# A change to a kernel

A Trainium2 kernel in raw Bass. Each change is traced through the code before it is run; then its result is given, and at the end why.

## The kernel

This version passes the check below. Parts that the changes do not touch are left out, as marked.

~~~python
from contextlib import ExitStack
import concourse.bass as bass
from concourse import mybir
ALU = mybir.AluOpType
ACT = mybir.ActivationFunctionType
# ... lines 6 to 11 stand in the diff
WS = 16.0
MAGIC = 12582912.0
EPS = 1e-5
QMAX = 127.0
BIG = 1e30
def flamingo(nc, x, ctx_seq, g_xattn, g_ffn,
             w_ref, b_ref, w_attn, b_attn, w_proj, b_proj,
             clip_x, clip_down, w_gate, w_up, w_down,
             w_q, b_q, w_k, b_k, w_v, b_v, w_o, b_o,
             gate_w, gate_b, w1, b1, w2, b2, out):
    B, T, D = x.shape
    TC = ctx_seq.shape[1]
    NT = B * T
    H = 16
    DH = D // H
    KC = D // P
    NTILE = -(-NT // P)
    LAST = NT - (NTILE - 1) * P
    FULL = NTILE - 1
    S0 = T + TC
    NI = w_gate.shape[0]
    NIB = -(-NI // P)
    LASTI = NI - (NIB - 1) * P
    E = w1.shape[0]
    DF = w1.shape[2]
    FC = DF // P
    CH = -(-TC // 3)
    CSZ = [CH, (TC - CH) // 2, (TC - CH) // 2]
    COFF = [0, CSZ[0], CSZ[0] + CSZ[1]]
    KROWS = 4 * DH
    IROW = 96
    KX = IROW + H
    SCALE = DH ** -0.5 / (WS * WS)
    CTX_BIAS = -2.0
    VW = DH + 1
    HM = H // 2
    HG = 4
    VS = 32
    GW = HG * VS
    WIDE0 = 512
    TT = [(t * P, P if t < FULL else LAST) for t in range(NTILE)]
    xf = x.rearrange("b t d -> (b t) d")
    of = out.rearrange("b t d -> (b t) d")
    q_dram = nc.dram_tensor("q_scratch", (H, 2, DH, NT), F16, kind="Internal").ap()
    sk_dram = nc.dram_tensor("own_key_scratch", (H, DH, 2, NT), F16, kind="Internal").ap()
    k_dram = [nc.dram_tensor(f"k{l}_scratch", (B, H, DH, 2, TC), F16, kind="Internal").ap() for l in range(2)]
    v1_dram = nc.dram_tensor("v1_scratch", (B, CH, 3 * H * VW), F32, kind="Internal").ap()
    top = ExitStack()
    with top:
        def sb(name, shape, dt=F32, es=top):
            return es.enter_context(nc.sbuf_tensor(name, shape, dt))
        def sem(name):
            return top.enter_context(nc.semaphore(name))
        PS = top.enter_context(nc.psum_tensor("PS", [P, 8, 512], F32))
        wide = [PS[:, 2 * w:2 * w + 2, :].rearrange("p a n -> p (a n)") for w in range(4)]
        sm_bank = [PS[:, 0, :], PS[:, 1, :]]
        st_bank = [PS[:, 2, :], PS[:, 3, :]]
        pv_bank = [PS[:, 4, :], PS[:, 5, :]]
        misc = [PS[:, 5, :], PS[:, 6, :], PS[:, 7, :]]
        xr = sb("xr", [P, NTILE, D])
        xn = sb("xn", [P, NTILE, D])
        xT = sb("xT", [P, 2 * KC, NT], F16)
        xTh, xTl = xT[:, 0:KC, :], xT[:, KC:2 * KC, :]
        ident = sb("ident", [P, P])
        ones = sb("ones", [P, P])
        stats = sb("stats", [P, NTILE, 6])
        mv = sb("mv", [P, NTILE, 2])
        veps = sb("veps", [P, NTILE])
        rstd = sb("rstd", [P, NTILE])
        mhalf = sb("mhalf", [P, NTILE])
        gts = sb("gts", [P, 4])
        tg = sb("tg", [P, 4])
        tgs = sb("tgs", [P, 4])
        clips = sb("clips", [P, 2])
        clipt = sb("clipt", [P, 2])
        bcol = sb("bcol", [P, 5, 2])
        brow = sb("brow", [P, 3, D])
        bpr = sb("bpr", [P, 2, D])
# ... lines 90 to 92 left out
        wph = sb("wph", [P, 2, KC, D], F16)
        wpl = sb("wpl", [P, 2, KC, D], F16)
        w1k = sb("w1k", [P, 4, KC, D], F16)
        w1kh, w1kl = w1k[:, 0:2], w1k[:, 2:4]
        aT = sb("aT", [P, 2 * KC, NT], F16)
# ... lines 98 to 105 left out
        def region(start, end):
            at = [start]
            def put(name, shape, dt=F32):
# ... lines 109 to 111 left out
                t = nc.alloc_sbuf_tensor_at(name, shape, dt, offset=at[0])
# ... lines 113 to 116 left out
        WE0 = 98272
# ... lines 118 to 189 left out
        def transpose_rows(pe, n, kc, k=None):
# ... lines 191 to 229 left out
        KSa = in_all("KS", [P, 2, H, S0], F16)
        KS = [KSa[0:KX, p] for p in range(2)]
        QS = [in_all(f"QS{p}", [KX, H, T], F16) for p in range(2)]
        aall = aallw[0:T]
        mx = [in_all(f"mx{p}", [T, H]) for p in range(2)]
        delta = in_all("delta", [H, H], F16)
        rdens = [in_all(f"rden{p}", [T, H]) for p in range(2)]
        pvs = in_all("pvs", [GW, H // HG * T])
        PT = nc.alloc_sbuf_tensor_at("PT", [P, 4, H, T], F32, offset=124576)
        Vc = [in_first(f"Vc{p}", [CH, 3, H, VS]) for p in range(2)]
        qh = in_first("qh", [P, KC, NT], F16)
        ql = in_first("ql", [P, KC, NT], F16)
# ... lines 242 to 247 left out
        qh1, ql1 = (xna[:, m * NT:(m + 1) * NT].bitcast(F16).rearrange("p (k n) -> p k n", k=KC) for m in range(2))
# ... lines 249 to 252 left out
        kc_ = [[r[:, :, :].rearrange("p a d -> p (a d)")[:, p * 2 * TC:(p + 1) * 2 * TC].bitcast(F16).rearrange(
            "p (k s t) -> p k s t", s=2, k=KC) for p in range(2)] for r in (ru, rd_)]
        kfree = nc.alloc_sbuf_tensor_at("block_weights", [P, 2 * KC * NI + NIB * D], F16, offset=201856)
        b1raw = nc.alloc_sbuf_tensor_at("b1raw", [E * FC, P], F32, offset=210560)
# ... lines 257 to 266 left out
        cTh = [in_first(f"cTh{p}", [P, KC, TC], F16) for p in range(2)]
        cTl = [in_first(f"cTl{p}", [P, KC, TC], F16) for p in range(2)]
# ... lines 269 to 272 left out
        wah = in_first("wah", [P, KC, 3 * D], F16)
        wal = in_first("wal", [P, KC, 3 * D], F16)
        wrh = in_first("wrh", [P, KC, D], F16)
        wrl = in_first("wrl", [P, KC, D], F16)
        wvh = in_first("wvh", [P, KC, 2, D], F16)
        wvl = in_first("wvl", [P, KC, 2, D], F16)
# ... lines 279 to 283 left out
        r_l1.append(PTf[:, 3, 0:KC * D].rearrange("p (k n) -> p k n", k=KC))
# ... lines 285 to 461 left out
        def dve_norm(dve, j, o, bsum):
# ... lines 463 to 467 left out
            nc.vector.tensor_tensor(aall[:, bass.ds(2 * j + o, 1), :].rearrange("p a (h d) -> p (a h) d", h=H),
# ... lines 469 to 474 left out
        def sp_ctx(sp, j, o):
            p = o % 2
            b = 2 * j + o
            src = ctx_seq[bass.ds(b, 1), :, :].rearrange("a t d -> (a t) d")
# ... lines 479 to 488 left out
        def sp_keys_out(sp, j, o, l):
            p = o % 2
            for mb in range(KC):
                sp.dma_start(k_dram[l][bass.ds(2 * j + o, 1), mb * HM:(mb + 1) * HM, :, :, :].rearrange(
                    "b h d s t -> (b h d) (s t)"), kc_[l][p][:, mb, :, :].rearrange("p s t -> p (s t)")
                    ).then_inc(s_kw[l][p], 16)
        def sp_queries_in(sp, j, o, mb):
            hs = slice(mb * HM, (mb + 1) * HM)
            src = q_dram[hs, :, :, bass.ds((2 * j + o) * T, T)].rearrange("h a d t -> (a d) h t")
            for s_ in range(2):
                sp.dma_start(QS[o % 2][s_:KROWS:2, hs, :], src).then_inc(s_ks[o % 2][mb], 16)
        def sp_keys_in(sp, j, o, hs, dst, dram, own, done):
            b = 2 * j + o
            if own:
                src = dram[hs, :, :, bass.ds(b * T, T)].rearrange("h d s t -> (d s) h t")
            else:
                src = dram[bass.ds(b, 1), hs].rearrange("b h d s t -> (d s) (b h) t")
# ... lines 506 to 517 left out
        with nc.Block() as block:
            @block.sync
            def _(sp):
# ... lines 521 to 555 left out
                def round0(j, u, ctx, keys, nxt):
# ... lines 557 to 570 left out
                    if nxt:
                        sp.wait_ge(s_mf, n0 + (NW0 if keys else 2) + 1)
                        sp.dma_start(v1_dram[bass.ds(2 * j + u + 1, 1)].rearrange("b p n -> (b p) n"),
# ... lines 574 to 591 left out
            def _(pool):
# ... lines 593 to 616 left out
                def own_values(b, p):
                    nc.gpsimd.tensor_copy(VSB[p][:, :, 0:VW], Vs[:, bass.ds(b, 1), :, :].rearrange("p a h v -> p (a h) v")
# ... lines 619 to 640 left out
            def _(act):
# ... lines 642 to 705 left out
                def round0(j, u, keys, nxt, weights=False):
                    nh0 = MISC0 + MISCR * (2 * j + u)
                    for t in range(16):
                        act_exp(act, j, u, t, 0, 0)
                        if weights and 4 <= t < 4 + NIB + KC // 2:
# ... lines 711 to 728 left out
            def _(pe):
# ... lines 730 to 749 left out
                for n in range(2):
                    pe.wait_ge(s_wf, 8 + n - 3)
                    for i in range(2):
                        for kc in range(KC):
                            for ob in range(KC):
                                o0 = 512 * i + kc * D + ob * P
                                last = nc.tensor.transpose(wide[(8 + n) % 4][:, o0:o0 + P],
# ... lines 757 to 787 left out
                def round0(j, u, keys, nxt, first=False, weights=False):
# ... lines 789 to 791 left out
                    for t in range(16):
# ... lines 793 to 808 left out
                        if weights and t >= 9:
# ... lines 810 to 814 left out
                    if weights:
# ... lines 816 to 826 left out
            def _(dve):
# ... lines 828 to 929 left out
                for k, (m, kc, ibs) in enumerate(WPIECES):
                    dve.wait_ge(s_ft, k + 1)
                    if m < 2:
                        c0, c1 = ibs[0] * P, min(NI, (ibs[-1] + 1) * P)
                        last = nc.vector.tensor_scalar((wgT, wuT)[m][:, kc, c0:c1], misc[k % 3][:, 0:c1 - c0], -MAGIC,
# ... lines 935 to 956 left out
        def pe_attT(pe, kc, name):
            pe_free(pe, name)
            for b in range(B):
                o0 = 512 * (b // 4) + (b % 4) * T
                last = nc.tensor.transpose(W(name)[:, o0:o0 + T], aall[:, b, kc * P:(kc + 1) * P], ident[0:T, 0:T])
# ... lines 962 to 971 left out
        def pe_out_proj(pe, l, names):
            for t, (t0, tn) in enumerate(TT):
                if t % 4 == 0:
                    pe_free(pe, names[t // 4])
                o0 = (t % 4) * D
                for kc in range(KC):
                    last = split3(pe, W(names[t // 4])[0:tn, o0:o0 + D], aTh[:, kc, t0:t0 + tn],
# ... lines 979 to 983 left out
        def dve_residual(dve, names, scalar):
            for name, rows, t0, t1 in tile_groups(*names):
                dve.wait_ge(s_wd, U[name] + 1)
                o0 = (t0 % 4) * D
                ins = nc.vector.scalar_tensor_tensor(
                    out=xr[0:rows, t0:t1, :], in0=W(name)[0:rows, o0:o0 + (t1 - t0) * D].rearrange(
# ... lines 990 to 1017 left out
        hq = in_ffn("hq", [P, NIB, NT], F16)
# ... lines 1019 to 1028 left out
        with nc.Block() as block:
            @block.gpsimd
            def _(pool):
                pool_rstd(pool, 1)
            @block.scalar
            def _(act):
# ... lines 1035 to 1050 left out
            def _(pe):
# ... lines 1052 to 1090 left out
            @block.vector
            def _(dve):
                def link(ins):
                    ins.then_inc(s_dve, 1)
                    step[0] += 1
                    dve.wait_ge(s_dve, step[0])
                link(nc.vector.memset(small[:, :], 0.0))
                dve.wait_ge(s_b1t, 1)
                nc.vector.tensor_scalar(b1c[:, :, :].rearrange("p e f -> p (e f)"), b1T, WS, None, ALU.mult)
                for kc in range(KC):
                    dve_attT(dve, kc, f"a{kc}")
                for k in range(KC):
                    last = nc.vector.tensor_scalar(dgd[:, k, :], ident[:, :], wm[:, 2 * NIB + k:2 * NIB + k + 1], None,
                                                   ALU.mult)
                last.then_inc(s_fm, 1)
                dve_residual(dve, ("p0", "p1"), tgs[:, 0:1])
                layernorm_stats(dve)
                layernorm_rows(dve, 1)
                dve.wait_ge(s_xn, 2 * NTILE)
                nc.vector.tensor_reduce(small[:, 2:3], xn[:, :, :], XY, ALU.max, apply_absolute_value=True
                                        ).then_inc(s_am, 1)
                dve.wait_ge(s_wd, U["sd"] + 1)
                nc.vector.tensor_copy(sdb[:, :], W("sd")[:, 0:D]).then_inc(s_wf, 1)
                dve_max_bcast(dve, "xm", "xb", clipt[:, 0:1], 4)
                link(nc.vector.tensor_scalar(xn[:, :, :], xn[:, :, :], small[:, 5:6], MAGIC, ALU.mult, ALU.add))
                nc.vector.tensor_scalar(xn[:, :, :], xn[:, :, :], MAGIC + QMAX, MAGIC - QMAX - 1.0, ALU.min, ALU.max
                                        ).then_inc(s_xq, 1)
                nc.vector.tensor_scalar(fac[:, 0:2, :].rearrange("p m i -> p (m i)"), wm[:, 0:2 * NIB], small[:, 4:5],
                                        None, ALU.mult).then_inc(s_sc, 1)
                dve.wait_ge(s_sc, 1)
                for kc in range(KC):
                    dve.wait_ge(s_wd, U[f"x{kc}"] + 1)
                    nc.vector.tensor_scalar(xTh[:, kc, :], W(f"x{kc}")[:, 0:NT], -MAGIC, None, ALU.add).then_inc(s_wf, 1)
                link(nc.vector.memset(hmx[:, :], 0.0))
                for ib in range(NIB + 1):
                    if ib < NIB:
                        n = P if ib < NIB - 1 else LASTI
                        dve.wait_ge(s_th, ib + 1)
                        dve.wait_ge(s_wd, U[f"up{ib}"] + 1)
                        nc.vector.scalar_tensor_tensor(out=hid[0:n, ib, :], in0=W(f"up{ib}")[0:n, 0:NT],
                                                       scalar=fac[0:n, 1, ib:ib + 1], in1=th[ib % 2][0:n, :],
                                                       op0=ALU.mult, op1=ALU.mult).then_inc(s_wf, 2)
                    if ib > 0:
                        i = ib - 1
                        n = P if i < NIB - 1 else LASTI
                        dve.wait_ge(s_wf, U[f"up{i}"] + 1)
                        ins = nc.vector.tensor_reduce(hmx[0:n, i:i + 1], hid[0:n, i, :], X, ALU.max,
                                                      apply_absolute_value=True)
                link(ins)
                nc.vector.tensor_reduce(small[:, 2:3], hmx[:, :], X, ALU.max).then_inc(s_am, 1)
                dve_max_bcast(dve, "hm", "hb", clipt[:, 1:2], 6)
                for ib in range(NIB):
                    n = P if ib < NIB - 1 else LASTI
                    link(nc.vector.tensor_scalar(hid[0:n, ib, :], hid[0:n, ib, :], small[0:n, 7:8], MAGIC,
                                                 ALU.mult, ALU.add))
                    nc.vector.tensor_scalar(hid[0:n, ib, :], hid[0:n, ib, :], MAGIC + QMAX, MAGIC - QMAX - 1.0,
                                            ALU.min, ALU.max).then_inc(s_hq, 1)
                link(nc.vector.tensor_scalar(sdb[:, :], sdb[:, :], small[:, 6:7], tg[:, 2:3], ALU.mult, ALU.mult))
                for name, rows, t0, t1 in tile_groups("y0", "y1"):
                    dve.wait_ge(s_wd, U[name] + 1)
                    o0 = (t0 % 4) * D
                    ins = nc.vector.tensor_tensor(
                        xn[0:rows, t0:t1, :], W(name)[0:rows, o0:o0 + (t1 - t0) * D].rearrange("p (t d) -> p t d", d=D),
                        sdb[0:rows, :].unsqueeze(1).to_broadcast([rows, t1 - t0, D]), ALU.mult)
                    if t1 in (4, NTILE):
                        ins.then_inc(s_wf, 1)
                        dve.wait_ge(s_wf, U[name] + 1)
                    else:
                        link(ins)
                    link(nc.vector.tensor_tensor(xr[0:rows, t0:t1, :], xr[0:rows, t0:t1, :], xn[0:rows, t0:t1, :],
                                                 ALU.add))
        SMN, STN, NBN = H * B, 16 * B, B
        SMH1 = [2, 1, 2, 2, 1, 2, 2, 1, 2, 1, 0, 0]
        NSTEP1 = 10
        PVT1 = (5, 8, 11)
        HIT1 = (5, 8)
        PVL1 = 1
        NTURN1 = 4
# ... lines 1169 to 1174 stand in the diff
        assert 143776 + 3 * H * VW * 4 <= WE0 + 3 * 8 * KC * DF
        b2p = w1k[:, :, :, :].rearrange("p a k n -> p (a k n)")
        s_ws = [sem(f"expert_step_staged{p}") for p in range(2)]
        s_whi = sem("expert_high_halves_made")
        s_wlo = sem("expert_low_halves_made")
        s_vz = sem("second_values_cleared")
        NWS = 2 * E
        LATE = 2 * (E - 3)
        s_wx = [sem(f"late_step_staged{k}") for k in range(3)]
        s_b2 = sem("second_biases_split")
        c16 = wph[:, 0, :, :].rearrange("p k n -> p (k n)")
        tri, all1, id16, k2 = (c16[:, m * P:(m + 1) * P] for m in range(4))
        c32 = wpl[:, 0, :, :].rearrange("p k n -> p (k n)").bitcast(F32)
        NS = (2 * NT + E * (P - 1)) // P
        NP_ = 2 * NTILE
        iob = c32[:, 0:P]
        ioa = c32[:, P:P + NS]
        ioam = c32[:, P + NS:P + 2 * NS]
        padi = c32[:, P + 2 * NS:P + 2 * NS + 1]
        rsel = c32[:, P + 2 * NS + 1:P + 2 * NS + 2]
        tok = c32[:, P + 2 * NS + 2:P + 2 * NS + 2 + NTILE]
        s_cr = sem("routing_constants_made")
        def pool_step_load(pool, n):
            if n == 2:
                pool.wait_ge(s_b2, 1)
            elif n > 2:
                pool.wait_ge(s_wlo, n - 2)
            if n == 0:
                pool.dma_start(stg[0][0:2, :], b2.rearrange("e n -> (e n)").partition_broadcast(2)
                               ).then_inc(s_ws[0], 16)
            else:
                e = E - 1 - (n - 1) // 2
                if n % 2 == 1:
                    src, dst = w1[e].rearrange("(k p) n -> p k n", p=P), stg[1].rearrange("p (k n) -> p k n", k=KC)
                else:
                    src, dst = w2[e].rearrange("(f p) n -> p f n", p=P), stg[0].rearrange("p (f n) -> p f n", f=FC)
                pool.dma_start(dst, src).then_inc(s_ws[n % 2], 16)
        def pool_biases_low(pool):
            pool.wait_ge(s_whi, 1)
            nc.gpsimd.tensor_scalar(b2p[0:2, :], b2p[0:2, :], rsel[0:2, :], None, ALU.mult).then_inc(s_cr, 1)
            pool.wait_ge(s_cr, 3)
            nc.gpsimd.tensor_tensor(b2p[0:2, :], stg[0][0:2, :], b2p[0:2, :], ALU.subtract).then_inc(s_b2, 1)
        def act_step_part(act, e, m, full, q):
            if q == 0:
                act.wait_ge(s_ws[(m + 1) % 2], 16 * full)
            cs = slice(q * KC * DF // 2, (q + 1) * KC * DF // 2)
            ins = nc.scalar.activation(WE[:, bass.ds(e, 1), 2 * m, cs].rearrange("p a n -> p (a n)"),
                                       stg[(m + 1) % 2][:, cs], ACT.Copy, scale=WS)
            if q == 1:
                ins.then_inc(s_whi, 1)
        def dve_step_low(dve, e, m, n, raw):
            dve.wait_ge(s_whi, n + 1)
            dve.sem_inc(s_lb, 1)
            hi, lo = (WE[:, bass.ds(e, 1), 2 * m + r, :].rearrange("p a n -> p (a n)") for r in range(2))
            nc.vector.scalar_tensor_tensor(out=lo, in0=raw, scalar=WS, in1=hi, op0=ALU.mult,
                                           op1=ALU.subtract).then_inc(s_wlo, 1)
        def step_of(n):
            return E - 1 - (n - 1) // 2, (n - 1) % 2
        def late_raw(n):
            if n in (LATE, LATE + 1):
                return stg[n % 2], s_ws[n % 2], 16 * (n // 2 + 1)
            if n >= LATE + 5:
                return stg[(n - LATE - 5) % 2], s_ws[(n - LATE - 5) % 2], 16 * (LATE // 2 + 2)
            k = n - LATE - 2
            raw = WE[:, 0, 2 * k:2 * k + 2, :].rearrange("p a n -> p (a n)").bitcast(F32) if k < 2 else \
                aallw[:, :, :].rearrange("p b d -> p (b d)")
            return raw, s_wx[k], 16
        def pool_late_load(pool, n):
            raw, loaded, _ = late_raw(n)
            if n == LATE + 1:
                pool.wait_ge(s_wlo, LATE - 1)
            elif n == LATE + 4:
                pool.wait_ge(s_wd, U["o_a1"] + 1)
            elif n >= LATE + 5:
                pool.wait_ge(s_wlo, n - 5)
            e, m = step_of(n)
            if m == 0:
                pool.dma_start(raw.rearrange("p (k n) -> p k n", k=KC), w1[e].rearrange("(k p) n -> p k n", p=P)
# ... lines 1253 to 1264 left out
        with nc.Block() as block:
            @block.sync
            def _(sp):
# ... lines 1268 to 1278 left out
                def round1(j, u, keys, nxt):
                    p = u % 2
                    i = 2 * j + u
                    if nxt:
                        sp.wait_ge(s_vc[p], j + 1)
                        sp.dma_start(vst[:, :, :].rearrange("p a v -> p (a v)"),
                                     v1_dram[bass.ds(i + 1, 1)].rearrange("b p n -> (b p) n")).then_inc(s_vl, 16)
# ... lines 1286 to 1296 left out
            def _(pool):
# ... lines 1298 to 1303 left out
                nc.gpsimd.iota(ioa, pattern=[[1, NS]], base=0, channel_multiplier=0,
                               allow_small_or_imprecise_dtypes=True)
                nc.gpsimd.iota(ioam, pattern=[[1, NS]], base=int(MAGIC), channel_multiplier=0,
# ... lines 1307 to 1315 left out
                nc.gpsimd.memset(k2, WS)
# ... lines 1317 to 1320 left out
                nc.gpsimd.affine_select(out=k2, in_=k2, compare_op=ALU.is_ge, fill=0.0, base=1, pattern=[[0, P]],
                                        channel_multiplier=-1).then_inc(s_cr, 1)
                pool.wait_ge(s_wd, U["q1"] + 1)
                nc.gpsimd.memset(b2p, 0.0)
# ... lines 1325 to 1334 left out
            def _(act):
# ... lines 1336 to 1341 left out
                nc.scalar.activation(b2p[0:2, :], stg[0][0:2, :], ACT.Copy, scale=WS)
# ... lines 1343 to 1364 left out
            def _(pe):
# ... lines 1366 to 1375 left out
                for _ in range(46):
# ... lines 1377 to 1380 left out
                def round1(j, o, first, nxt):
                    h = 0
                    for t in range(NST1):
# ... lines 1384 to 1390 left out
                        if nxt:
                            for _ in range(SMH1[t]):
# ... lines 1393 to 1406 left out
            def _(dve):
# ... lines 1408 to 1429 left out
        in_moe = region(86368, WE0)
        hh, hl = ([in_moe(f"{n}{q}", [P, FC, P], F16) for q in range(2)] for n in ("hidden_high", "hidden_low"))
        xg = [in_moe(f"gathered{q}", [P, 2, D], F16) for q in range(3)]
        idx = in_moe("slot_tokens", [P, NS], I32)
        csl = in_moe("slot_shares", [P, NS])
        em = in_moe("tile_experts", [1, NS], I32)
        ew = in_moe("tile_weights_ready", [1, NS], I32)
        low = in_moe("low", [P, E, E])
        xhl = nc.alloc_sbuf_tensor_at("xhl", [P, NTILE, 2, D], F16, offset=86368)
        zrow = nc.alloc_sbuf_tensor_at("zrow", [P, 2, D], F16, offset=86368 + NTILE * 4 * D)
# ... lines 1440 to 1443 left out
        OA = xTa[:, NP_ * P:NP_ * P + NP_ * 3 * NS].rearrange("p (i j a) -> p i j a", i=NP_, j=3)
        in_aT = [0]
        def over_aT(n, dt):
# ... lines 1447 to 1450 left out
            return v.bitcast(dt) if dt != F16 else v
        ysb = [over_aT(D, F32) for _ in range(2)]
        xgT = [over_aT(2 * KC * P, F16).rearrange("p (l k n) -> p l k n", l=2, k=KC) for _ in range(2)]
# ... lines 1454 to 1456 left out
        slot, tmag, tneg, brem, cpr = (over_aT(NP_, F32) for _ in range(5))
        chi = over_aT(NP_, F16)
        val = over_aT(NP_ * 3, F32).rearrange("p (i j) -> p i j", i=NP_)
        both = over_aT(NTILE * E, F16)
# ... lines 1461 to 1464 left out
        kt, st, emf = bprf[:, 0:E], bprf[:, E:2 * E], bprf[0:1, 2 * E:2 * E + NS]
        stp = brp[:, 0:E * E].rearrange("p (a b) -> p a b", a=E)
        ohp = brp[:, 0:NP_ * NS].rearrange("p (i a) -> p i a", i=NP_)
        emp = brp[:, NP_ * NS:NP_ * NS + NS * E].rearrange("p (a b) -> p a b", a=NS)
        ezp = brp[:, NP_ * NS + NS * E:NP_ * NS + NS * E + NS]
        x_dram = nc.dram_tensor("rows_scratch", (NT + P, 2 * D), F16, kind="Internal").ap()
        WB = [PS[:, 2 * q:2 * q + 2, :].rearrange("p a (f n) -> p (a f) n", n=P) for q in range(2)]
        YB_ = [PS[:, 4 + q, 0:D] for q in range(2)]
        TB_ = [PS[:, 6 + l, 0:D].rearrange("p (k n) -> p k n", k=KC) for l in range(2)]
        pfx = PS[:, 6, 0:(NTILE + 1) * E].rearrange("p (t e) -> p t e", e=E)
        sls = PS[:, 7, 0:3 * NS].rearrange("p (j a) -> p j a", j=3)
# ... lines 1476 to 1505 left out
        with nc.Block() as block:
            @block.sync
            def _(sp):
# ... lines 1509 to 1524 left out
            def _(pool):
# ... lines 1526 to 1530 left out
                for n in range(LATE + 1, LATE + 6):
# ... lines 1532 to 1537 left out
                pool_late_load(pool, LATE + 6)
                def gather(a):
                    nc.gpsimd.indirect_dma_start(
                        out=xg[a % 3][:, :, :].rearrange("p l d -> p (l d)"), out_offset=None, in_=x_dram[:, :],
                        in_offset=bass.IndirectOffsetOnAxis(ap=idx[:, a:a + 1], axis=0)).then_inc(s_xg[a % 3], 16)
# ... lines 1543 to 1547 left out
                for a in range(NS):
                    if a + 3 < NS:
# ... lines 1550 to 1554 left out
                    nc.gpsimd.indirect_dma_start(
                        out=of[:, :], out_offset=bass.IndirectOffsetOnAxis(ap=idx[:, a:a + 1], axis=0),
                        in_=ysb[a % 2], in_offset=None, bounds_check=NT - 1, oob_is_err=False, compute_op=ALU.add
                        ).then_inc(s_out, 16)
                pool.wait_ge(s_out, 16 * NS)
            @block.scalar
            def _(act):
                def act_step(act, n):
                    raw, loaded, count = late_raw(n)
                    act.wait_ge(loaded, count)
                    if n >= LATE + 5:
                        act.wait_ge(s_wlo, n - 3)
                    e, m = step_of(n)
                    nc.scalar.activation(WE[:, e, 2 * m, :], raw, ACT.Copy, scale=WS).then_inc(s_whi, 1)
                for kc in range(KC):
                    act_attT(act, kc, f"o_a{kc}")
                for n in range(LATE, LATE + 3):
                    act_step(act, n)
                for i, (t0, t1) in enumerate(((0, 4), (4, NTILE))):
                    act.wait_ge(s_xn, 3 * NTILE + t1)
                    nc.scalar.activation(xhl[:, t0:t1, 0, :], xn[:, t0:t1, :], ACT.Copy).then_inc(s_xh, 1)
                act.wait_ge(s_wd, U["m_x0"] + 1)
                nc.scalar.activation(xT32[:, 0, :], W("m_x0")[:, 0:NT], ACT.Copy).then_inc(s_xa, 1)
                act_step(act, LATE + 3)
                act.wait_ge(s_lg, 1)
                nc.scalar.activation(sc[:, :, :], lg[:, :, :], ACT.Exp).then_inc(s_ex, 1)
                for n in range(LATE + 4, LATE + 7):
                    act_step(act, n)
                def turned(a):
                    act.wait_ge(s_tT, a + 1)
                    if a >= 2:
                        act.wait_ge(s_hd, 2 * (a - 1))
                    nc.scalar.activation(xgT[a % 2][:, 0], TB_[0], ACT.Copy).then_inc(s_th, 1)
                def highs(a, i):
                    act.wait_ge(s_r, 2 * a + i + 1)
                    if a >= 2 and i == 0:
                        act.wait_ge(s_yd, a - 1)
                    fs = slice(i * HF, (i + 1) * HF)
                    nc.scalar.activation(hh[a % 2][:, fs, :], rr[a % 2][:, fs, :], ACT.Relu).then_inc(s_hh, 1)
                def share_out(a):
                    act.wait_ge(s_yd, a + 1)
                    if a >= 2:
                        act.wait_ge(s_out, 16 * (a - 1))
                    nc.scalar.activation(ysb[a % 2], YB_[a % 2], ACT.Identity, scale=csl[:, a:a + 1], bias=0.0
                                         ).then_inc(s_ys, 1)
                turned(0)
                turned(1)
                act.wait_ge(s_cs, 1)
                for a in range(NS):
                    for i in range(2):
                        highs(a, i)
                    if a > 0:
                        share_out(a - 1)
                    if a + 2 < NS:
                        turned(a + 2)
                share_out(NS - 1)
            @block.tensor
            def _(pe):
                for kc in range(KC):
                    pe_attT(pe, kc, f"o_a{kc}")
                pe.wait_ge(s_wf, U["o_a1"] + 1)
                pe_out_proj(pe, 1, ("o_p0", "o_p1"))
                for kc in range(KC):
                    pe_free(pe, f"m_x{kc}")
                    transpose_rows(pe, U[f"m_x{kc}"], kc, 3)
                pe.wait_ge(s_xa, 1)
                pe.wait_ge(s_xd, 1)
                pe.wait_ge(s_wf, U["o_p1"] + 1)
                for t, (t0, tn) in enumerate(TT):
                    for kc in range(KC):
                        last = nc.tensor.matmul(W("rt")[0:tn, t * E:(t + 1) * E], xT32[:, kc, t0:t0 + tn],
                                                gwr[:, kc, :], start=(kc == 0), stop=(kc == KC - 1))
                last.then_inc(s_lgd, 1)
                pe.wait_ge(s_cr, 2)
                pe.wait_ge(s_mk, 1)
                nc.tensor.matmul(PS[:, 6, 0:NTILE * E], tri, both, start=True, stop=False, skip_group_check=True)
                for t in range(NTILE):
                    n = NTILE - t
                    last = nc.tensor.matmul(pfx[:, t + 1:, :], all1,
                                            both[:, t * E:(t + 1) * E].unsqueeze(1).to_broadcast([P, n, E]),
                                            start=False, stop=(t == NTILE - 1), skip_group_check=True)
                last.then_inc(s_pf, 1)
                for i in range(NP_):
                    if i % NTILE == 0:
                        pe.wait_ge(s_oh, i // NTILE + 1)
                    last = nc.tensor.matmul(PS[:, 7, 0:3 * NS], OB[:, i, :], OA[:, i].rearrange("p j a -> p (j a)"),
                                            start=(i == 0), stop=(i == NP_ - 1))
                last.then_inc(s_sl, 1)
                def turn(a):
                    pe.wait_ge(s_xg[a % 3], 16 * (a // 3 + 1))
                    if a >= 1:
                        pe.wait_ge(s_th, a)
                        pe.wait_ge(s_tl, a)
                    for l in range(2):
                        for kc in range(KC):
# ... lines 1650 to 1658 stand in the diff
                        pe.wait_ge(s_r, 2 * (a - 1))
                    pe.wait_ge(s_wlo, ready)
                    for f in range(FC):
# ... lines 1662 to 1707 stand in the diff
                    ins.then_inc(s_dve, 1)
                    step[0] += 1
                    dve.wait_ge(s_dve, step[0])
                def dve_step(dve, n):
                    dve_step_low(dve, *step_of(n), n, late_raw(n)[0])
                dve_bias_in(dve, 1)
                for kc in range(KC):
                    dve_attT(dve, kc, f"o_a{kc}")
                dve_step(dve, LATE)
                dve_residual(dve, ("o_p0", "o_p1"), tgs[:, 1:2])
                dve.sem_inc(s_rs, 1)
                layernorm_stats(dve)
                layernorm_rows(dve, 3)
                link(nc.vector.memset(lg[:, :, :], 0.0))
                dve.wait_ge(s_wd, U["m_x1"] + 1)
                nc.vector.tensor_copy(xT32[:, 1, :], W("m_x1")[:, 0:NT]).then_inc(s_xd, 1)
                for n in range(LATE + 1, LATE + 3):
                    dve_step(dve, n)
                dve.wait_ge(s_lgd, 1)
                for rows, t0, t1 in ((P, 0, FULL), (LAST, FULL, NTILE)):
                    ins = nc.vector.tensor_tensor(
                        lg[0:rows, t0:t1, :], W("rt")[0:rows, t0 * E:t1 * E].rearrange("p (t e) -> p t e", e=E),
                        gbr[0:rows, :].unsqueeze(1).to_broadcast([rows, t1 - t0, E]), ALU.add)
                link(ins)
                bc = [P, NTILE, E]
                link(nc.vector.tensor_reduce(red[:, :], lg[:, :, :], X, ALU.max))
                nc.vector.tensor_tensor(lg[:, :, :], lg[:, :, :], red[:, :].unsqueeze(2).to_broadcast(bc),
                                        ALU.subtract).then_inc(s_lg, 1)
                b4 = [P, NTILE, E, E]
                other, own = sc[:, :, :].unsqueeze(2).to_broadcast(b4), sc[:, :, :].unsqueeze(3).to_broadcast(b4)
                dve.wait_ge(s_ex, 1)
                link(nc.vector.tensor_reduce(red[:, :], sc[:, :, :], X, ALU.add))
                link(nc.vector.reciprocal(red[:, :], red[:, :]))
                link(nc.vector.tensor_tensor(sc[:, :, :], sc[:, :, :], red[:, :].unsqueeze(2).to_broadcast(bc), ALU.mult))
                nc.vector.tensor_tensor(cmp_, other, own, ALU.is_gt)
                link(nc.vector.tensor_tensor(eqq, other, own, ALU.is_equal))
                dve.wait_ge(s_low, 2)
                link(nc.vector.tensor_tensor(eqq, eqq, low[:, :, :].unsqueeze(1).to_broadcast(b4), ALU.mult))
                link(nc.vector.tensor_tensor(cmp_, cmp_, eqq, ALU.add))
                link(nc.vector.tensor_reduce(rk[:, :, :], cmp_, X, ALU.add))
                nc.vector.memset(rk[LAST:2 * LAST, FULL, :], float(E + 1))
                link(nc.vector.memset(rk[2 * LAST:P, FULL, :], float(E + 1)))
                nc.vector.tensor_scalar(both, rk[:, :, :].rearrange("p t e -> p (t e)"), 2.0, None, ALU.is_lt
                                        ).then_inc(s_mk, 1)
                b5 = [P, 2, NTILE, E]
                for r in range(2):
                    ins = nc.vector.tensor_scalar(pair[:, r], rk[:, :, :], float(r), None, ALU.is_equal)
                link(ins)
                link(nc.vector.tensor_tensor(prod, pair, sc[:, :, :].unsqueeze(1).to_broadcast(b5), ALU.mult))
                link(nc.vector.tensor_reduce(cpr.rearrange("p (r t) -> p r t", r=2), prod, X, ALU.add))
                link(nc.vector.tensor_scalar(cpr, cpr, tg[:, 3:4], 16384.0, ALU.mult, ALU.mult))
                link(nc.vector.tensor_copy(chi, cpr))
                for r in range(2):
                    nc.vector.tensor_copy(val[:, r * NTILE:(r + 1) * NTILE, 0], tok)
                nc.vector.tensor_copy(val[:, :, 1], chi)
                link(nc.vector.tensor_tensor(val[:, :, 2], cpr, chi, ALU.subtract))
                dve.wait_ge(s_pf, 1)
                link(nc.vector.tensor_scalar(kt, pfx[:, NTILE, :], (P - 1) / 2.0, 1.0 / P, ALU.add, ALU.mult))
                link(nc.vector.tensor_scalar(kt, kt, MAGIC, None, ALU.add))
                link(nc.vector.scalar_tensor_tensor(
                    out=stp, in0=kt.unsqueeze(1).to_broadcast([P, E, E]), scalar=-MAGIC,
                    in1=low[:, :, :].rearrange("p a b -> p b a"), op0=ALU.add, op1=ALU.mult))
                link(nc.vector.tensor_reduce(st, stp, X, ALU.add))
                link(nc.vector.scalar_tensor_tensor(
                    out=spos, in0=st.unsqueeze(1).to_broadcast(bc), scalar=float(P), in1=pfx[:, 0:NTILE, :],
                    op0=ALU.mult, op1=ALU.add))
                link(nc.vector.tensor_tensor(prod, pair, spos.unsqueeze(1).to_broadcast(b5), ALU.mult))
                link(nc.vector.tensor_reduce(slot.rearrange("p (r t) -> p r t", r=2), prod, X, ALU.add))
                s2 = slot.rearrange("p (r t) -> p r t", r=2)
                nc.vector.memset(s2[LAST:2 * LAST, :, FULL], -1.0)
                link(nc.vector.memset(s2[2 * LAST:P, :, FULL], -1.0))
                link(nc.vector.tensor_scalar(tmag, slot, -(P - 1) / 2.0, 1.0 / P, ALU.add, ALU.mult))
                link(nc.vector.tensor_scalar(tmag, tmag, MAGIC, None, ALU.add))
                link(nc.vector.tensor_scalar(tneg, tmag, -MAGIC, -float(P), ALU.add, ALU.mult))
                nc.vector.tensor_tensor(brem, slot, tneg, ALU.add)
                link(nc.vector.tensor_tensor(ohp, tmag.unsqueeze(2).to_broadcast([P, NP_, NS]),
                                             ioam.unsqueeze(1).to_broadcast([P, NP_, NS]), ALU.is_equal))
                b6 = [P, NP_, 3, NS]
                nc.vector.tensor_tensor(OA, ohp.unsqueeze(2).to_broadcast(b6), val.unsqueeze(3).to_broadcast(b6), ALU.mult)
                for r in range(2):
                    i0, i1 = r * NTILE, (r + 1) * NTILE
                    b7 = [P, NTILE, P]
                    nc.vector.tensor_tensor(OB[:, i0:i1, :], brem[:, i0:i1].unsqueeze(2).to_broadcast(b7),
                                            iob.unsqueeze(1).to_broadcast(b7), ALU.is_equal).then_inc(s_oh, 1)
                be = [P, NS, E]
                link(nc.vector.tensor_tensor(emp, st.unsqueeze(1).to_broadcast(be), ioa.unsqueeze(2).to_broadcast(be),
                                             ALU.is_gt))
                link(nc.vector.tensor_reduce(emf, emp[0:1], X, ALU.add))
                nc.vector.tensor_copy(em[0:1, :], emf)
                nc.vector.tensor_scalar(ew[0:1, :], emf, -2.0, float(NWS), ALU.mult, ALU.add).then_inc(s_em, 1)
                dve.wait_ge(s_sl, 1)
                link(nc.vector.tensor_scalar(ezp, sls[:, 0, :], 0.0, padi, ALU.is_equal, ALU.mult))
                nc.vector.scalar_tensor_tensor(out=idx[:, :], in0=sls[:, 0, :], scalar=-1.0, in1=ezp, op0=ALU.add,
                                               op1=ALU.add).then_inc(s_ix, 1)
                link(nc.vector.tensor_copy(csl[:, :], sls[:, 1, :]))
                link(nc.vector.tensor_tensor(csl[:, :], csl[:, :], sls[:, 2, :], ALU.add))
                nc.vector.tensor_scalar(csl[:, :], csl[:, :], 1.0 / (16384.0 * WS * WS), None, ALU.mult
                                        ).then_inc(s_cs, 1)
                dve.wait_ge(s_em, 1)
                ex = []
                def expert_in(a):
                    _, v = nc.values_load_multi_w_load_instructions(
# ... lines 1810 to 1816 stand in the diff
                    if a >= 2:
                        dve.wait_ge(s_hd, 2 * (a - 1))
                    nc.vector.tensor_copy(xgT[a % 2][:, 1], TB_[1]).then_inc(s_tl, 1)
                def bias(a, i, e):
                    dve.wait_ge(s_hd, 2 * a + i + 1)
                    if a >= 2 and i == 0:
                        dve.wait_ge(s_hl, 2 * (a - 1))
                    fs = slice(i * HF, (i + 1) * HF)
                    nc.vector.tensor_tensor(rr[a % 2][:, fs, :], WB[a % 2][:, fs, :],
                                            b1c[:, bass.ds(e, 1), fs].rearrange("p a f -> p (a f)").unsqueeze(2
                                            ).to_broadcast([P, HF, P]), ALU.add).then_inc(s_r, 1)
                def lows(a, i):
                    dve.wait_ge(s_hh, 2 * a + i + 1)
                    if a >= 2 and i == 0:
                        dve.wait_ge(s_yd, a - 1)
                    fs = slice(i * HF, (i + 1) * HF)
                    nc.vector.scalar_tensor_tensor(out=hl[a % 2][:, fs, :], in0=rr[a % 2][:, fs, :], scalar=0.0,
                                                   in1=hh[a % 2][:, fs, :], op0=ALU.max, op1=ALU.subtract
# ... lines 1835 to 1840 stand in the diff
                    for i in range(2):
                        lows(a, i)
                    if a + 2 < NS:
                        turned(a + 2)
                    if a + 1 < NS:
                        expert_in(a + 1)
_INS = ['x', 'ctx_1024', 'g_xattn', 'g_ffn', 'L0_xattn_w_ref', 'L0_xattn_b_ref', 'L0_xattn_w_attn',
        'L0_xattn_b_attn', 'L0_xattn_w_proj', 'L0_xattn_b_proj', 'L0_ffn_clip_x', 'L0_ffn_clip_down',
        'L0_ffn_w_gate', 'L0_ffn_w_up', 'L0_ffn_w_down', 'L1_xattn_w_q', 'L1_xattn_b_q', 'L1_xattn_w_k',
        'L1_xattn_b_k', 'L1_xattn_w_v', 'L1_xattn_b_v', 'L1_xattn_w_o', 'L1_xattn_b_o', 'L1_ffn_gate_w',
        'L1_ffn_gate_b', 'L1_ffn_w1', 'L1_ffn_b1', 'L1_ffn_w2', 'L1_ffn_b2']
def kernel(**inputs):
    import numpy as _np
    import concourse.bacc as _bacc
    from concourse import mybir as _mybir
    from concourse.bass_utils import run_bass_kernel_spmd as _run
    nc = _bacc.Bacc("TRN2", target_bir_lowering=False, num_devices=1)
    arrays, args = {}, []
    for name in _INS:
        a = _np.ascontiguousarray(inputs[name])
        arrays[f"in_{name}_dram"] = a
        args.append(nc.dram_tensor(f"in_{name}_dram", a.shape, _mybir.dt.from_np(a.dtype), kind="ExternalInput").ap())
    dt = _mybir.dt.from_np(_np.dtype("float32"))
    args.append(nc.dram_tensor("out_0_dram", inputs["x"].shape, dt, kind="ExternalOutput").ap())
    flamingo(nc, *args)
    r = _run(nc, [arrays], core_ids=[0])
    return r.results[0]["out_0_dram"]
~~~

## The check

Each version is built for the chip and then run in the instruction-level simulator with its race detector on. The run must end, and the outputs must be finite and agree with the reference within bounds. A version can fail by a data race, a semaphore race, a deadlock, NaN or inf, wrong values, a read of memory that it has not written, or a refusal by the build. The simulator fills memory that was never written with NaN and refuses most reads of bytes that still belong to an earlier tile.

## Change 1, to the kernel above

~~~diff
--- before.py
+++ after.py
@@ -6,6 +6,7 @@
 F32 = mybir.dt.float32
 F16 = mybir.dt.float16
 I32 = mybir.dt.int32
+U8 = mybir.dt.uint8
 X = mybir.AxisListType.X
 XY = mybir.AxisListType.XY
 P = 128
@@ -1169,6 +1170,8 @@
         NST1 = 12
         QB = 16 * 8
         WE = nc.alloc_sbuf_tensor_at("WE", [P, E, 4, KC * DF], F16, offset=WE0)
+        WEB = 4 * KC * DF * 2
+        WEb = nc.alloc_sbuf_tensor_at("WE_bytes", [P, E * WEB], U8, offset=WE0)
         stg = [share[:, p * KC * DF:(p + 1) * KC * DF] for p in range(2)]
         s_lb = sem("expert_low_half_begun")
         vst = nc.alloc_sbuf_tensor_at("values_staged", [CH, 3 * H, VW], F32, offset=143776)
@@ -1650,9 +1653,9 @@
                             last = nc.tensor.matmul(TB_[l][:, kc, :], xg[a % 3][:, l, kc * P:(kc + 1) * P], id16,
                                                     start=(kc == 0), stop=(kc == KC - 1), skip_group_check=True)
                     last.then_inc(s_tT, 1)
-                def weights(e, m, c0, c1):
-                    return WE[:, bass.ds(e, 1), m, c0:c1].rearrange("p a n -> p (a n)")
-                def hidden(a, e, ready):
+                def weights(ready, m, c0, c1):
+                    return WEb[:, bass.ds((NWS - ready) * (WEB // 2) + 2 * (m * KC * DF + c0), 2 * (c1 - c0))].bitcast(F16)
+                def hidden(a, ready):
                     pe.wait_ge(s_th, a + 1)
                     pe.wait_ge(s_tl, a + 1)
                     if a >= 2:
@@ -1662,46 +1665,36 @@
                         for kc in range(KC):
                             o0 = kc * DF + f * P
                             for m, l in ((0, 0), (0, 1), (1, 0)):
-                                last = nc.tensor.matmul(WB[a % 2][:, f, :], weights(e, m, o0, o0 + P), xgT[a % 2][:, l, kc, :],
+                                last = nc.tensor.matmul(WB[a % 2][:, f, :], weights(ready, m, o0, o0 + P), xgT[a % 2][:, l, kc, :],
                                                         start=(f % HF == 0 and kc == 0 and m == 0 and l == 0),
                                                         stop=(f % HF == HF - 1 and kc == KC - 1 and m == 1),
                                                         skip_group_check=True)
                         if f % HF == HF - 1:
                             last.then_inc(s_hd, 1)
-                def outcome(a, e):
+                def outcome(a, ready):
                     if a >= 2:
                         pe.wait_ge(s_ys, a - 1)
-                    nc.tensor.matmul(YB_[a % 2], k2, b2p[:, 0:E * D].rearrange("p (e d) -> p e d", e=E)[
-                        :, bass.ds(e, 1), :].rearrange("p a d -> p (a d)"), start=True, stop=False)
+                    nc.tensor.matmul(YB_[a % 2], k2, b2p[:, bass.ds((NWS - ready) * (D // 2), D)], start=True, stop=False)
                     for f in range(FC):
                         if f % HF == 0:
                             pe.wait_ge(s_hl, 2 * a + f // HF + 1)
                         for lhs, m in ((hh, 2), (hl, 2), (hh, 3)):
-                            last = nc.tensor.matmul(YB_[a % 2], lhs[a % 2][:, f, :], weights(e, m, f * D, (f + 1) * D),
+                            last = nc.tensor.matmul(YB_[a % 2], lhs[a % 2][:, f, :], weights(ready, m, f * D, (f + 1) * D),
                                                     start=False, stop=(f == FC - 1 and m == 3))
                     last.then_inc(s_yd, 1)
                 pe.wait_ge(s_em, 1)
-                ex, er = [], []
-                def expert_in(a):
-                    _, v = nc.values_load_multi_w_load_instructions(
-                        em[0:1, a:a + 1], engines=[mybir.EngineType.PE], min_val=0, max_val=E - 1)
-                    ex.append(v[0])
-                    _, v = nc.values_load_multi_w_load_instructions(
-                        ew[0:1, a:a + 1], engines=[mybir.EngineType.PE], min_val=NWS - 2 * (E - 1), max_val=NWS)
-                    er.append(v[0])
-                expert_in(0)
+                _, er = nc.values_load_multi_w_load_instructions(
+                    ew[0:1, 0:NS], engines=[mybir.EngineType.PE], min_val=NWS - 2 * (E - 1), max_val=NWS)
                 pe.wait_ge(s_cs, 1)
                 turn(0)
                 turn(1)
-                hidden(0, ex[0], er[0])
+                hidden(0, er[0])
                 for a in range(NS):
-                    if a + 1 < NS:
-                        expert_in(a + 1)
                     if a + 2 < NS:
                         turn(a + 2)
                     if a + 1 < NS:
-                        hidden(a + 1, ex[a + 1], er[a + 1])
-                    outcome(a, ex[a])
+                        hidden(a + 1, er[a + 1])
+                    outcome(a, er[a])
             @block.vector
             def _(dve):
                 def link(ins):
@@ -1810,7 +1803,7 @@
                         em[0:1, a:a + 1], engines=[mybir.EngineType.DVE], min_val=0, max_val=E - 1)
                     ex.append(v[0])
                 expert_in(0)
-                for n in range(LATE + 3, LATE + 7):
+                for n in range(LATE + 3, LATE + 5):
                     dve_step(dve, n)
                 def turned(a):
                     dve.wait_ge(s_tT, a + 1)
@@ -1835,6 +1828,8 @@
                                                    ).then_inc(s_hl, 1)
                 turned(0)
                 turned(1)
+                for n in range(LATE + 5, LATE + 7):
+                    dve_step(dve, n)
                 for a in range(NS):
                     for i in range(2):
                         bias(a, i, ex[a])
~~~

### Trace

1. Hunks in order.
   - `U8` is added.
   - `WEB` and `WEb` are added: a byte view [P, E*WEB] at `WE0`, the same offset as `WE`.
   - `weights` now takes `ready` and slices `WEb` by bytes, then bitcasts to F16. `hidden` loses `e`.
   - `outcome` takes `ready` and slices `b2p` by `bass.ds((NWS - ready) * (D // 2), D)`.
   - PE's per-slot `expert_in` is dropped. One load of `ew[0:1, 0:NS]` replaces it, and PE no longer reads `em`.
   - DVE runs steps LATE+3 and LATE+4 before `turned(0)`, and LATE+5 and LATE+6 after `turned(1)`. This touches `stg`, `WE`, `s_whi`, `s_lb`, `s_wlo`, `s_tl` and `xgT`.

2. Is `NWS - ready` really 2e? DVE writes `em` from `emf`, and `ew` from `emf, -2.0, float(NWS), ALU.mult, ALU.add`. So ready = NWS - 2e, and NWS - ready = 2e exactly in I32. For e = E-1, ready = 2; for e = 0, ready = NWS. The declared range `min_val=NWS - 2 * (E - 1), max_val=NWS` is those two ends. Both rows come from one `emf`, so the old `em` index and the new one agree for every slot.

3. Byte offset in `weights`. `WE` is [P, E, 4, KC*DF] of F16, so one expert is 4*KC*DF*2 = WEB bytes. 2e*(WEB//2) = e*WEB, and the tail 2*(m*KC*DF + c0) is element (m, c0) in bytes. The length 2*(c1-c0) becomes c1-c0 F16 elements.
   - First: e = 0, m = 0, c0 = 0 gives byte 0.
   - Middle: e = 1, m = 1, c0 = P gives WEB + 2*(KC*DF + 128), which is WE[:, 1, 1, 128:].
   - Last: e = E-1, m = 3, f = FC-1 ends at (E-1)*WEB + 2*(3*KC*DF + FC*D). FC*D = DF*D/P = KC*DF, so the end is E*WEB, the tensor's edge.

   Every offset is even, so the F16 alignment rule in the Trainium skill's SBUF page is kept; that page leaves register-held starts unchecked by the assert. The partition step E*WEB is even too, and the partition stays dim 0. The operand shape is [P, 128] in `hidden` and [P, D] in `outcome`, as before.

4. Does bitcasting a register-offset slice scale the offset? The printed code has bitcasts on static slices (`xna[...]`, `c32`) and dynamic slices without bitcast, but not the two together. The arithmetic is right if the access pattern's byte address is preserved, which is what a bitcast means. The builder's handling is not printed, so this remains a residual risk and not a finding.

5. Who writes those bytes under the new name? ACT writes `WE[:, e, 2 * m, :]` for the high halves and DVE writes `lo` into index 2*m + 1. `WEb` has the same base and size, so the memory is the same. PE's `pe.wait_ge(s_wlo, ready)` stands before the first use in `hidden`. Step n raises `s_wlo` to n, since n = 0 is the bias step and goes through `s_b2`. For e = E-1, steps 1 and 2 give 2; for e = 0, steps LATE+5 and LATE+6 give NWS = LATE+6. DVE waits `s_whi, n + 1` before each low half, so the high half is complete as well. `outcome(a)` follows its own `hidden(a)` on PE, and `s_wlo` only rises. Closed.

6. Bias operand: e*D, length D, maximum end (E-1)*D + D = E*D, the span the old code took as `b2p[:, 0:E * D]`. D is even (a multiple of P), so `D // 2` loses nothing. Rows other than 0 and 1 are zeroed by `nc.gpsimd.memset(b2p, 0.0)`.

7. The single register load. `pe.wait_ge(s_em, 1)` precedes it, and `s_em` is raised by the `ew` instruction itself, so all NS columns are complete. `er` is indexed `er[0]` to `er[NS-1]`, which matches the slice length. `hidden(a + 1, ...)` is guarded by `a + 1 < NS`. NS values now live on PE at once, where the old code loaded one slot ahead. NS is (2*NT + E*127)//128; NT and E are not printed, and neither is the register limit. `ex` is gone from PE, so there is one value per slot and not two. Register exhaustion is possible but nothing printed shows it.

8. Deadlock through the moved DVE steps? Take the waits one engine at a time.
   - ACT runs steps LATE+4 to LATE+6 before `turned(0)`. `act.wait_ge(s_wlo, n - 3)` asks LATE+2 for LATE+5 and LATE+3 for LATE+6. DVE still performs LATE+3 before its `turned(0)`.
   - Had LATE+3 moved as well, ACT would stall before `turned(0)`; but `range(LATE + 3, LATE + 5)` keeps it early.
   - Pool: `pool.wait_ge(s_wlo, n - 5)` asks LATE and LATE+1. Both are met early.
   - PE: `turn(0)` needs the gather; `turn(1)` needs `s_th` >= 1 and `s_tl` >= 1. DVE `turned(0)` waits `s_tT` >= 1 only, and `turned(1)` waits `s_tT` >= 2, which `turn(1)` raises before `hidden(0)`.
   - `hidden(0)` waits `s_wlo` >= ready, at worst NWS. DVE reaches LATE+5 and LATE+6 right after `turned(1)`, with `s_whi` already raised by ACT before ACT's `turned(0)`.

   No printed cycle. Lines 1543 to 1547, before the gathers, are left out; a wait there on a late `s_wlo` or `s_lb` value would matter, and cannot be read.

9. Buffer hazards from the move. Step LATE+5 reads `stg[0]` and LATE+6 `stg[1]`; no later Pool load reuses them, LATE+6 being the last. DVE `turned` writes `xgT[.][:, 1]`, carved over `aT`, and reads `TB_[1]`. ACT's `turned(0)` could already overlap DVE's late steps in the old order, since `s_cs` and `s_em` were raised before them, so that pairing is not new. Step LATE+5's low half lands in WE[:, 0, 1], formerly the raw of LATE+2. ACT's reading of it is covered by `s_whi`, and DVE's own by ACT's `s_wlo` >= LATE+2, which precedes the `s_whi` that step LATE+5 waits on. Step LATE+6 writes WE[:, 0, 3], raw of LATE+3: ACT waited for `s_wlo` >= LATE+3 before raising the `s_whi` that DVE awaits. Ordered.

10. PSUM. `TB_` is in banks 6 and 7; DVE reads bank 7, ACT bank 6, and the next `turn` waits both `s_th` and `s_tl`. The first `turn` waits for `s_cs`, after the last read of `sls`. The moved steps touch no PSUM, so the collision rule in the Trainium skill's PSUM page is not engaged by them. `bias(0, 0, ...)` waits `s_hd` before reading `WB`, unchanged.

11. Weighing. No certain fault appears. The open risks are the builder's treatment of a dynamic byte slice with bitcast and the NS live registers, both build matters, then the unseen lines before the gathers. The riskiest access is PE's read of `WEb` while DVE's last steps now finish later; `pe.wait_ge(s_wlo, ready)` with ready = NWS - 2e closes it. The forecast is that the version passes.

Verdict before the run: it passes the check (chance of passing: 77 in 100).

### Result

The version read memory that it had not written, or went out of bounds.

~~~text
RuntimeError: Attempt to read data for sbuf tensor WE_bytes_4017 (id: 81) accessed memory that's potentially conflicting with
  - WE_4016 (line 1172, 
~~~

## Trying a fix

The message names `WE_bytes_4017` as the tensor being read, and `WE_4016`, allocated at line 1172, as the conflicting owner; it is cut after that line number. The change allocates `WE_bytes` as a second tensor at `WE0`. The scalar engine's high halves and the vector engine's low halves are written through `WE`, while `weights`, in `hidden` and `outcome`, reads only `WEb`. Nothing printed writes `WE_bytes`. Equal addresses therefore do not suffice: the bytes belong to `WE`, and the read under the other tensor is refused even after `s_wlo` has reached `ready`. The added allocation sets this off. A repair can supply the byte view from `WE` itself. Deriving `WEb` there mends both users and leaves the one-register byte offset intact. `b2p` is still read through its own tensor, so it needs nothing.

~~~diff
--- before.py
+++ after.py
@@ -1172,5 +1172,5 @@
         WE = nc.alloc_sbuf_tensor_at("WE", [P, E, 4, KC * DF], F16, offset=WE0)
         WEB = 4 * KC * DF * 2
-        WEb = nc.alloc_sbuf_tensor_at("WE_bytes", [P, E * WEB], U8, offset=WE0)
+        WEb = WE[:, :, :, :].rearrange("p e m n -> p (e m n)").bitcast(U8)
         stg = [share[:, p * KC * DF:(p + 1) * KC * DF] for p in range(2)]
         s_lb = sem("expert_low_half_begun")
~~~

Writer and reader now use the one tensor `WE`, so the ownership conflict should go. Flattening four contiguous parts gives E * WEB bytes per partition, exactly the old byte view, so every offset stays the same and no space is added. The new risk is a bitcast to U8 followed by a register-held slice and a bitcast back to F16. A fault in the moved low-half steps could also have been hidden, but their printed waits close. Passing is likely. Chance of passing: 86 in 100.

The patched version passed the check.

The run confirms the single-owner view, the register-held byte slice bitcast back to F16, and the one load of `ew`; it was not made on a chip. `WEb` covers the same bytes at the same offsets, and no engine, wait or order changes. The patch therefore puts the simulator's ownership record right while the program does the same as before. It gives up no overlap and no part of the change.

## Why change 1 failed

The rule that decides the case comes from the stated check: most reads of bytes that still belong to another tensor are refused, even when both tensors start at the same address. Before the change, PE's weight operands were slices of `WE`, the tensor that ACT and DVE write, so one name covered both sides.

A chip should not be harmed by this fault: both names start at `WE0`, the offsets agree, and `pe.wait_ge(s_wlo, ready)` orders PE's read after the writes. That is from the code; not run on a chip.

The trace in hindsight. Step 5 went wrong. It asked "Who writes those bytes under the new name?" and answered "`WEb` has the same base and size, so the memory is the same." That answers by address where the question was about the name. It assumed that the simulator follows bytes only, although the stated check refuses most reads of bytes that still belong to an earlier tile.

The code showed the contrast before the run: `late_raw` reinterprets the bytes as a view of `WE` itself, `WE[:, 0, 2 * k:2 * k + 2, :]...bitcast(F32)`.

Step 11 picked the right access and closed it with `s_wlo`, which orders the engines but does not pass bytes from one tensor to another. The doubts left in steps 4 and 7, the bitcast of a dynamic slice and the NS live values, are settled for the build and simulator: the patched version keeps both. The offsets in step 3 and the waits in step 8 recount correctly.

To carry over. When a change adds a second `alloc_sbuf_tensor_at` over live bytes to read them, as another dtype or as the same one, check that the bytes are written through that same tensor. A bitcast view of one allocation keeps a single owner, whereas an equal offset and a correct wait do not.
